# A change to a kernel

A Trainium2 kernel in raw Bass. Each change is traced through the code before it is run; then its result is given, and at the end why.

## The inputs

From the reference program:

~~~python
kernel_name = 'mk_gps_d1_gnn_r8_8b9cd9'
~~~

The reference program's inputs, by name, type and shape:

~~~text
x: float32 [6250, 512]
src: int32 [100000]
dst: int32 [100000]
L0_gnn_W_self: float32 [512, 512]
L0_gnn_W_neigh: float32 [512, 512]
L0_gnn_bias: float32 [512]
L0_gnn_gamma: float32 [512]
L0_gnn_beta: float32 [512]
L0_mix_w_qkv: float32 [1536, 512]
L0_mix_w_out: float32 [512, 512]
L0_mix_b_out: float32 [512]
L0_ffn_gate_w: float32 [8, 512]
L0_ffn_gate_b: float32 [8]
L0_ffn_sw1: float32 [2, 256, 512]
L0_ffn_sb1: float32 [2, 256]
L0_ffn_sw2: float32 [2, 512, 256]
L0_ffn_sb2: float32 [2, 512]
L0_ffn_rw1: float32 [8, 256, 512]
L0_ffn_rb1: float32 [8, 256]
L0_ffn_rw2: float32 [8, 512, 256]
L0_ffn_rb2: float32 [8, 512]
~~~

## The kernel

This version passes the check below. Parts that the changes do not touch are left out, as marked.

~~~python
from contextlib import ExitStack
import concourse.bass as bass
from concourse import mybir
ALU = mybir.AluOpType
ACT = mybir.ActivationFunctionType
AX_X = mybir.AxisListType.X
F32 = mybir.dt.float32
F16 = mybir.dt.float16
I32 = mybir.dt.int32
U32 = mybir.dt.uint32
RMAX = bass.bass_isa.ReduceOp.max
N, D = 6250, 512
E_EDGES = 100000
T = 125
NT = N // T
G = 2
NG = NT // G
GT = G * T
KC = D // 128
SLOTS = 17
SPAN = SLOTS * 128
EPAD = E_EDGES + SPAN
EP, EC = 125, E_EDGES // 125
NE, FE = 8, 256
NS = 2
FC = (NS + NE) * FE // 128
CH = 256
CAP = -(-N // CH) * CH
MINS = -(-2 * N // CH)
MAXS = 2 * N // CH + 2 * NE
T16 = T // 16 * 16
SPLIT = 9
NEWTON = 3
HID = (NS + NE) * FE
EPS = 1e-5
XS = 2048.0
QS = 16384.0
KVQ, SN, W1, W2, GW, HB, MH = range(7)
PER2 = FC // KC
def gps_layer_kernel(nc, x, edges, dst_flat, w_kv, w_q, w_sn, w_out, w_gate, w_1, w_2, b_1, b_2, rows, gate_b, out):
    table = nc.dram_tensor("table", [N, 2 * D], F16).ap()
    xnt = nc.dram_tensor("xnt", [NG, 128, 2 * KC * GT], F16).ap()
    x2d = nc.dram_tensor("x2d", [NG, 128, G * D], F32).ap()
    table2 = nc.dram_tensor("table2", [N, 2 * D], F16).ap()
    x2t = nc.dram_tensor("x2t", [NG, 128, 2 * KC * GT], F16).ap()
    slots = nc.dram_tensor("slots", [NE * CAP, 1], I32).ap()
    yd = nc.dram_tensor("yd", [MAXS * CH, D], F32).ap()
    with ExitStack() as ctx:
        def sb(name, shape, dt):
            return ctx.enter_context(nc.sbuf_tensor(name, shape, dt))
        names = """
            dst_in kvq_in sn_in w1_in w2_in small_in rows_in wout_in
            consts iota_set ident_set
            mx_done mx_all mx_scale w_conv_hi w_conv_lo
            edge_cast edge_viol edge_cnt edge_sum edge_step sched_set
            x_in0 x_in1 ln_step ln_var ln_rs ln_out
            xn_hi xn_lo tab_out0 tab_out1 xt_ps xt_hi xt_lo xt_out
            k_ps k_neg v_ps k_exp k_relu v_sb kf ksum_add ctx_ps
            ksum_ps m_ps ctx_sb ksum_sb kinv_set beta_set mf_set mf_max mh_all mh_scale mh_hi mh_done
            xt_in xg_in q_ps q_neg q_exp q_relu q_phi q_u den_ps q_den q_rec q_hat q_hi q_lo
            e_in gathered_a gathered_b onehot onehot_cnt deg_step ring_in agg_half agg_ps agg_end mean_sb
            mt_ps mt_hi mt_lo h_ps h_sb h_step h_gam h_res xb att_ps x2_sb z_step
            tn_sb tn_hi tn_lo tt_ps tt_sb gate_ps gate_dve gate_exp pos_ps
            rows2_out x2t_out x2_out scat slots_out disp_set yd_pos pos_set x2_pad cnt_ps cnt_step sched2_set
            b2_in ix_in g_in ct_ps ct_act ct_dve ch_ps c_gelu c_hi c_lo cp_ps y_sb y_st
            sb2_in sb2_sum dt_in0 dt_in1 dx_in0 dx_in1 yi_set yg_in0 yg_in1 d_f1 d_gelu d_hi d_lo d_f2 d_y d_res d_out0 d_out1
        """.split()
        sem = {n: ctx.enter_context(nc.semaphore(n)) for n in names}
        def pair(name):
            return [sem[name + "0"], sem[name + "1"]]
        Wsn = sb("Wsn", [128, 2, 8, D], F16)
        Wq = sb("Wq", [128, 2, KC, D], F16)
        Mh = sb("Mh", [128, 2, KC, D], F16)
        Wff = sb("Wff", [128, 2 * KC, 2, HID], F16)
        Wg = sb("Wg", [128, 2, KC, NE], F16)
        wgf = sb("wgf", [128, KC * NE], F32)
        b1 = sb("b1", [128, FC], F32)
        bias_bc = sb("bias_bc", [128, D], F32)
        gamma_bc = sb("gamma_bc", [128, D], F32)
        beta_bc = sb("beta_bc", [128, D], F32)
# ... lines 81 to 96 left out
        after = ohs[0:T, 0:2 * 3 * 2 * NT].bitcast(F32).rearrange("p (r n) -> p r n", r=3)
# ... lines 98 to 124 left out
        before = sb("before", [T, NE], F16)
        place = sb("place", [T, 2, NE], F32)
        placed = sb("placed", [T, 2, 2, NE], F32)
        posf = sb("posf", [T, 2, 2], F32)
        posi = sb("posi", [T, 2, 2], I32)
        tok = sb("tok", [T, 2], I32)
        eoff = sb("eoff", [128, NE], F32)
        wk = sb("wk", [T, NT, 2], F32)
        pos_all = sb("pos_all", [128, NT, 2], I32)
        pos = pos_all[0:T]
        yi = [sb(f"yi{b}", [128, 4], I32) for b in range(2)]
        wcur = [sb(f"wcur{b}", [T, 4], F32) for b in range(2)]
        tri16 = sb("tri16", [128, 128], F16)
        ident16 = sb("ident16", [128, 128], F16)
        ones16w = sb("ones16w", [128, 128], F16)
        idx = sb("idx", [128, 2], I32)
        sched2 = sb("sched2", [T, 16], I32)
        RING = SLOTS * 2 * D // 2
        region1 = sb("region1", [128, RING], F32)
        ring = region1[:, :].bitcast(F16).rearrange("p (s n) -> p s n", s=SLOTS)
        at = [0]
        def carve(region, n, dt=F32, parts=128):
            words = n if dt == F32 else n // 2
            v = region[0:parts, at[0]:at[0] + words]
            at[0] += words
            assert at[0] <= region.shape[1]
            return v if dt == F32 else v.bitcast(dt)
        xa = [carve(region1, D, parts=T) for _ in range(2)]
        xn = [carve(region1, D, parts=T) for _ in range(2)]
        tab = [carve(region1, 2 * D, F16, T) for _ in range(2)]
        xT = carve(region1, 2 * KC * GT, F16).rearrange("p (s k n) -> p s k n", s=2, k=KC)
# ... lines 156 to 206 left out
        bank = [ctx.enter_context(nc.psum_tensor(f"bank{b}", [128, 512], F32)) for b in range(8)]
        def two(b):
            return bank[b][:, 0:2 * GT].rearrange("p (c n) -> p c n", c=2)
        def four(b):
            return bank[b][:, 0:KC * T].rearrange("p (c n) -> p c n", c=KC)
        def parts16(b, n):
            return bank[b][:, :].bitcast(F16).rearrange("p (s k n) -> p s k n", s=2, k=KC)[:, :, :, 0:n]
        def both(j):
            return slice(j * T, (j + 1) * T)
        def w1(part, k, f):
            return Wff[:, k, part, f]
        def w2(part, f):
            return Wff[:, KC + f // PER2, part, f % PER2 * D:(f % PER2 + 1) * D]
# ... lines 220 to 229 left out
        NW = len(wlist)
        FF = NW - 2 * KC
        order = [FF, 0, FF + 1, 1, FF + 2, 2] + list(range(FF + 3, NW))
        wmm = nc.tensor.matmul
        def three(ps, xh, xl, wh, wl, first, last):
            wmm(ps, xh, wh, start=first, stop=False)
            wmm(ps, xh, wl, start=False, stop=False)
            return wmm(ps, xl, wh, start=False, stop=last)
        def past(i):
            return not isinstance(i, int) or i > 0
        def of(eng, value):
            return value if isinstance(value, int) else eng.to_reg(value)
        block = ctx.enter_context(nc.Block())
        @block.sync
        def _(sp):
# ... lines 245 to 258 left out
            def nodes(i):
                for j in range(G):
                    if past(i):
                        sp.wait_ge(sem["ln_out"], 2 * i + j - 1)
                    sp.dma_start(xa[j], x[bass.ds(i * GT + j * T, T), :]).then_inc(pair("x_in")[j], 16)
            nodes(0)
            with sp.Fori(1, NG) as i:
                nodes(i)
            def edge_steps(g, j):
# ... lines 268 to 271 left out
                with sp.Fori(lo, hi) as r:
                    later = (r - lo + 63) // 64 & 1
                    halves, rows = sp.to_reg(r + 1), sp.to_reg(later * r + 1)
                    sp.wait_ge(sem["agg_half"], halves)
                    sp.wait_ge(sem["ring_in"], rows)
                    off = nc.s_assert_within((first + (r - lo) * SPAN) * 2, 0, 2 * E_EDGES,
                                              skip_runtime_bounds_check_because="a tile has edges / SPAN steps, rounded up")
                    sp.dma_start(ebuf[j][:], edges[bass.ds(off, 2 * SPAN)].rearrange("(p q) -> p q", p=128)).then_inc(sem["e_in"], 16)
            sp.wait_ge(sem["sched_set"], 1)
            edge_steps(0, 0)
# ... lines 282 to 285 left out
            def load_xt(i):
                if past(i):
                    sp.wait_ge(sem["h_ps"], 2 * i)
                sp.dma_start(xTg.rearrange("p s k n -> p (s k n)"), xnt[bass.ds(i, 1), :, :].rearrange("a p n -> (a p) n")).then_inc(sem["xt_in"], 16)
            def load_x(i):
                if past(i):
                    sp.wait_ge(sem["h_res"], 2 * i)
                sp.dma_start(xg, x[bass.ds(i * GT, GT), :].rearrange("(j p) n -> p j n", j=G)).then_inc(sem["xg_in"], 16)
            def store_x2(i):
                sp.wait_ge(sem["x2_sb"], 2 * i + 2)
                sp.dma_start(x2d[bass.ds(i, 1), :, :].rearrange("a p n -> (a p) n"), x2_all.rearrange("p j n -> p (j n)")).then_inc(sem["x2_out"], 16)
            def store_normalised(i):
                sp.wait_ge(sem["tn_hi"], 2 * i + 2)
                sp.wait_ge(sem["tn_lo"], 2 * i + 2)
                sp.dma_start(table2[bass.ds(i * GT, GT), :].rearrange("(j p) n -> p j n", j=G), tab2).then_inc(sem["rows2_out"], 16)
                sp.wait_ge(sem["tt_sb"], 2 * i + 2)
                sp.dma_start(x2t[bass.ds(i, 1), :, :].rearrange("a p n -> (a p) n"), tT.rearrange("p s k n -> p (s k n)")).then_inc(sem["x2t_out"], 16)
            def group(i, prev, nxt):
                if nxt is not None:
                    edge_steps(nxt, 0)
                if nxt is not None:
                    edge_steps(nxt, 1)
                if prev is not None:
                    store_normalised(prev)
                if nxt is not None:
                    load_xt(nxt)
                    load_x(nxt)
                store_x2(i)
# ... lines 314 to 316 left out
            load_x(0)
            group(0, None, 1)
            with sp.Fori(1, NG - 1) as i:
                group(i, i - 1, i + 1)
            group(NG - 1, NG - 2, None)
            store_normalised(NG - 1)
            sp.wait_ge(sem["agg_end"], NT)
            for e in range(NE):
                sp.dma_start(b2bc[:, e, :], b_2[e:e + 1, :].partition_broadcast(128)).then_inc(sem["b2_in"], 16)
            sp.wait_ge(sem["sched2_set"], 1)
            sp.wait_ge(sem["scat"], 64 * NG)
            for e in range(NE):
                lo = sp.value_load(sched2[0:1, e:e + 1], min_val=2 * e, max_val=400) if e else 0
                hi = sp.value_load(sched2[0:1, e + 1:e + 2], min_val=2 * e + 2, max_val=400)
                if e == 0:
                    sp.dma_start(idx[:], slots[0:CH, :].rearrange("(p c) o -> p (c o)", p=128)).then_inc(sem["ix_in"], 16)
                with sp.Fori(lo if e else 1, hi) as r:
                    sp.wait_ge(sem["g_in"], r * 32)
                    off = nc.s_assert_within((r - lo) * CH + e * CAP, e * CAP, (e + 1) * CAP - CH,
                                              skip_runtime_bounds_check_because="an expert has tokens / CH steps, rounded up")
                    sp.dma_start(idx[:], slots[bass.ds(off, CH), :].rearrange("(p c) o -> p (c o)", p=128)).then_inc(sem["ix_in"], 16)
            sp.wait_ge(sem["x2_out"], 16 * NG)
            sp.wait_ge(sem["rows2_out"], 16 * NG)
            sp.wait_ge(sem["x2t_out"], 16 * NG)
            for k in range(NS):
                sp.dma_start(sb2[:, k, :], b_2[NE + k:NE + k + 1, :].partition_broadcast(T)).then_inc(sem["sb2_in"], 16)
            def load_turned(i, b, used=True):
                if used:
                    sp.wait_ge(sem["d_f1"], 2 * i - 2)
                sp.dma_start(tTd[b].rearrange("p s k n -> p (s k n)"), x2t[bass.ds(i, 1), :, :].rearrange("a p n -> (a p) n")).then_inc(pair("dt_in")[b], 16)
            def load_x2(i, b, used=True):
                if used:
                    sp.wait_ge(sem["d_res"], 2 * i - 2)
                sp.dma_start(acc[b].rearrange("p j n -> p (j n)"), x2d[bass.ds(i, 1), :, :].rearrange("a p n -> (a p) n")).then_inc(pair("dx_in")[b], 16)
            def store(i, b):
                sp.wait_ge(sem["d_res"], 2 * i + 2)
                rows = out[bass.ds(i * GT, GT), :].rearrange("(j p) n -> p j n", j=G)
                sp.dma_start(rows[0:T16], res[b][0:T16]).then_inc(pair("d_out")[b], 16)
                sp.dma_start(rows[T16:T], res[b][T16:T]).then_inc(pair("d_out")[b], 16)
            for b in range(2):
                load_turned(b, b, False)
                load_x2(b, b, False)
            with sp.Fori(0, (NG - 3) // 2) as m:
                for b in range(2):
                    store(2 * m + b, b)
                    load_x2(2 * m + b + 2, b)
                    load_turned(2 * m + b + 2, b)
            store(NG - 3, 0)
            load_x2(NG - 1, 0)
            load_turned(NG - 1, 0)
            store(NG - 2, 1)
            store(NG - 1, 0)
            sp.wait_ge(sem["d_out0"], 32 * (NG // 2 + 1))
            sp.wait_ge(sem["d_out1"], 32 * (NG // 2))
        @block.gpsimd
        def _(pool):
            pool.memset(ident[:], 0.0).then_inc(sem["ident_set"], 1)
            pool.memset(blk[:], 0.0).then_inc(sem["ident_set"], 1)
            pool.wait_ge(sem["ident_set"], 2)
            pool.affine_select(out=ident[:], in_=ident[:], compare_op=ALU.not_equal, fill=1.0, base=0,
                               pattern=[[-1, 128]], channel_multiplier=1).then_inc(sem["ident_set"], 1)
            for h in range(2):
                pool.wait_ge(sem["ident_set"], 3 + h)
                pool.memset(blk[64 * h:64 * h + 64, 64 * h:64 * h + 64], 1.0).then_inc(sem["ident_set"], 1)
            pool.wait_ge(sem["ident_set"], 5)
# ... lines 382 to 387 left out
            pool.wait_ge(sem["disp_set"], 1)
            pool.dma_start(slots.rearrange("(p c) o -> p (c o)", p=128), no_nodes).then_inc(sem["slots_out"], 16)
            pool.wait_ge(sem["mx_all"], 1)
            pool.partition_all_reduce(ma[:, 0:6], mg[:, 0:6], 128, RMAX).then_inc(sem["mx_all"], 1)
            def tabs(i):
                for j in range(G):
                    pool.wait_ge(sem["ln_var"], 2 * i + j + 1)
                    pool.tensor_tensor(rs[:, j, :], vs[:, j, :], half[0:T, :], ALU.pow).then_inc(sem["ln_rs"], 1)
                for j in range(G):
                    pool.wait_ge(sem["xn_lo"], 2 * i + j + 1)
                    pool.dma_start(table[bass.ds(i * GT + j * T, T), :], tab[j]).then_inc(pair("tab_out")[j], 16)
            def sums(i):
                for j in range(G):
                    pool.wait_ge(sem["kf"], 2 * i + j + 1)
                    pool.wait_ge(sem["ksum_add"], 2 * i + j + 1)
                    pool.tensor_tensor(kacc, kacc, kf[j], ALU.add).then_inc(sem["ksum_add"], 1)
            def xt_store(i):
                for j in range(G):
                    pool.wait_ge(sem["xt_lo"], 2 * i + j + 1)
                pool.dma_start(xnt[bass.ds(i, 1), :, :].rearrange("a p n -> (a p) n"), xT.rearrange("p s k n -> p (s k n)")).then_inc(sem["xt_out"], 16)
            pool.wait_ge(sem["w_conv_hi"], NW + 1)
            pool.wait_ge(sem["w_conv_lo"], NW + 1)
            pool.dma_start(yd[MINS * CH:MAXS * CH, :].rearrange("(p r) (h n) -> p (r h) n", p=128, h=2),
                           no_nodes.bitcast(F32)[:, None, 0:D // 2].broadcast_to([128, (MAXS - MINS) * CH // 128 * 2, D // 2])).then_inc(sem["slots_out"], 16)
            pool.memset(kacc, 0.0).then_inc(sem["ksum_add"], 1)
            tabs(0)
# ... lines 414 to 424 left out
            def gathers(g, j):
# ... lines 426 to 428 left out
                with pool.Fori(lo, hi) as r:
                    edges_in, rows_free = pool.to_reg((r + 1) * 16), pool.to_reg(r + 1)
                    pool.wait_ge(sem["consts"], 1)
                    pool.wait_ge(sem["e_in"], edges_in)
                    pool.wait_ge(sem["agg_half"], rows_free)
                    for s in range(SPLIT):
                        pool.indirect_dma_start(
                            out=ring[:, s, :], out_offset=None, in_=table,
                            in_offset=bass.IndirectOffsetOnAxis(ap=ebuf[j][:, 2 * s:2 * s + 1].bitcast(U32), axis=0),
                        ).then_inc(sem["gathered_a"], 16)
                    pool.wait_ge(sem["consts"], 1)
                    pool.wait_ge(sem["agg_ps"], rows_free)
                    for s in range(SPLIT, SLOTS):
                        pool.indirect_dma_start(
# ... lines 443 to 445 left out
            def dispatch(i):
                placed_in = of(pool, GATE_STEPS * i + 17)
                pool.wait_ge(sem["consts"], 1)
                pool.wait_ge(sem["gate_dve"], placed_in)
                for j in range(G):
                    for k in range(2):
                        pool.indirect_dma_start(
                            out=slots, out_offset=bass.IndirectOffsetOnAxis(ap=posi[:, j, k:k + 1].bitcast(U32), axis=0),
                            in_=tok[:, j:j + 1], in_offset=None,
                        ).then_inc(sem["scat"], 16)
            def residual(i):
                pool.wait_ge(sem["xg_in"], 16 * (i + 1))
                pool.tensor_tensor(xg, xg, beta_bc[0:T, None, :].broadcast_to([T, G, D]), ALU.add).then_inc(sem["xb"], 1)
# ... lines 459 to 467 left out
            gathers(1, 1)
            residual(1)
            gathers(2, 0)
            gathers(2, 1)
            with pool.Fori(2, NG - 1) as i:
                residual(i)
                gathers(i + 1, 0)
                dispatch(i - 2)
                gathers(i + 1, 1)
            residual(NG - 1)
            dispatch(NG - 3)
            dispatch(NG - 2)
            dispatch(NG - 1)
            pool.wait_ge(sem["agg_end"], NT)
            pool.wait_ge(sem["rows2_out"], 16 * NG)
            def rows_of(r):
                rows_free = of(pool, 2 * r)
                pool.wait_ge(sem["consts"], 1)
                if past(r):
                    pool.wait_ge(sem["ct_ps"], rows_free)
                for c in range(2):
                    pool.indirect_dma_start(
                        out=tg[:, c, :], out_offset=None, in_=table2,
                        in_offset=bass.IndirectOffsetOnAxis(ap=idx[:, c:c + 1].bitcast(U32), axis=0),
                    ).then_inc(sem["g_in"], 16)
            pool.wait_ge(sem["sched2_set"], 1)
            total = pool.value_load(sched2[0:1, NE:NE + 1], min_val=2 * NE, max_val=400)
            pool.wait_ge(sem["ix_in"], 16)
            rows_of(0)
            with pool.Fori(1, total) as r:
                list_in = pool.to_reg((r + 1) * 16)
                pool.wait_ge(sem["consts"], 1)
                pool.wait_ge(sem["ix_in"], list_in)
                rows_of(r)
            rows_of(total)
            all_out = pool.to_reg(total * 16 + 16)
            pool.wait_ge(sem["consts"], 1)
            pool.wait_ge(sem["y_st"], all_out)
            pool.wait_ge(sem["x2_out"], 16 * NG)
            pool.wait_ge(sem["x2t_out"], 16 * NG)
            def chosen_rows(i, b, used=True):
                if used:
                    pool.wait_ge(sem["d_y"], 4 * i - 4)
                pool.tensor_copy(yi[b][:], pos_all[:, bass.ds(2 * i, 2), :].rearrange("p j k -> p (j k)")).then_inc(sem["yi_set"], 1)
                pool.tensor_copy(wcur[b][:], wk[:, bass.ds(2 * i, 2), :].rearrange("p j k -> p (j k)")).then_inc(sem["yi_set"], 1)
                slots_in = of(pool, 2 * i + 2)
                pool.wait_ge(sem["consts"], 1)
                pool.wait_ge(sem["yi_set"], slots_in)
                for j in range(G):
                    for k in range(2):
                        pool.indirect_dma_start(
                            out=yr[b][:, j, k, :], out_offset=None, in_=yd,
                            in_offset=bass.IndirectOffsetOnAxis(ap=yi[b][:, 2 * j + k:2 * j + k + 1].bitcast(U32), axis=0),
                        ).then_inc(pair("yg_in")[b], 16)
# ... lines 522 to 530 left out
        def _(act):
# ... lines 532 to 538 left out
            act.activation(Wg[:, 0].rearrange("p k n -> p (k n)"), wgf[:], ACT.Copy, scale=sg[:, GW:GW + 1]).then_inc(sem["w_conv_hi"], 1)
            def hi(i):
                for j in range(G):
                    act.wait_ge(sem["ln_out"], 2 * i + j + 1)
                    if past(i):
                        act.wait_ge(pair("tab_out")[j], 16 * i)
                    act.activation(tab[j][:, 0:D], xn[j], ACT.Copy).then_inc(sem["xn_hi"], 1)
            def features(i):
                for j in range(G):
                    act.wait_ge(sem["k_neg"], 2 * i + j + 1)
                    if past(i):
                        act.wait_ge(sem["kf"], 2 * i + j - 1)
                    act.activation(kr[j], bank[2 + j][0:T, :], ACT.Relu, scale=sv[0:T, S_KV:S_KV + 1]).then_inc(sem["k_relu"], 1)
                    act.activation(ke[j], ke[j], ACT.Exp).then_inc(sem["k_exp"], 1)
                    act.wait_ge(sem["v_ps"], 2 * i + j + 1)
                    act.wait_ge(sem["ctx_ps"], 2 * i + 1)
                    act.activation(vf[j], bank[4 + j][0:T, :], ACT.Copy, scale=sv[0:T, S_KV:S_KV + 1]).then_inc(sem["v_sb"], 1)
            def hi_t(i):
                for j in range(G):
                    act.wait_ge(sem["xt_ps"], 2 * i + j + 1)
                    if past(i):
                        act.wait_ge(sem["v_ps"], 2 * i + j - 1)
                    if past(i):
                        act.wait_ge(sem["xt_out"], 16 * i)
                    act.activation(xT[:, 0, :, both(j)], four(j), ACT.Copy).then_inc(sem["xt_hi"], 1)
# ... lines 564 to 576 left out
            def split_normalised(i):
                for j in range(G):
                    act.wait_ge(sem["tn_sb"], 2 * i + j + 1)
                    if past(i):
                        act.wait_ge(sem["rows2_out"], 16 * i)
                        act.wait_ge(sem["tt_ps"], 2 * i)
                    act.activation(tab2[:, j, 0:D], tn[:, j, :], ACT.Copy).then_inc(sem["tn_hi"], 1)
            def turned(i):
                for j in range(G):
                    act.wait_ge(sem["tt_ps"], 2 * i + j + 1)
                    if past(i):
                        act.wait_ge(sem["gate_ps"], 2 * i)
                        act.wait_ge(sem["x2t_out"], 16 * i)
                    act.activation(tT[:, :, :, both(j)], parts16(j, T), ACT.Copy).then_inc(sem["tt_sb"], 1)
            def gate(i):
                act.wait_ge(sem["gate_dve"], GATE_STEPS * i + 6)
                if past(i):
                    act.wait_ge(sem["gate_dve"], GATE_STEPS * (i - 1) + 11)
                for j in range(G):
                    act.activation(ge[:, j, :], gl[:, j, :], ACT.Exp, bias=gs[:, j, 0:1], accum_out=gs[:, j, 1:2]).then_inc(sem["gate_exp"], 1)
                    act.activation(ew[:, j, :], g8[:, j, 0:2], ACT.Exp, bias=gs[:, j, 0:1]).then_inc(sem["gate_exp"], 1)
# ... lines 598 to 637 left out
            act.wait_ge(sem["agg_end"], NT)
            act.wait_ge(sem["sched2_set"], 1)
            def turned_rows(r):
                act.wait_ge(sem["ct_ps"], 2 * r + 1)
                if past(r):
                    act.wait_ge(sem["ch_ps"], r)
                act.activation(tTc[:, :, :, 0:128], parts16(2, 128), ACT.Copy).then_inc(sem["ct_act"], 1)
            def step(e, r):
                act.wait_ge(sem["ch_ps"], r + 1)
                if past(r):
                    act.wait_ge(sem["c_lo"], r)
                for c in range(2):
                    f = 2 * (NS + e) + c
                    act.activation(gelc[:, c, :], bank[0][:, c * CH:(c + 1) * CH], ACT.Gelu, bias=b1[:, f:f + 1],
                                   scale=sv[:, S_W1:S_W1 + 1]).then_inc(sem["c_gelu"], 1)
                turned_rows(r + 1)
                act.wait_ge(sem["c_gelu"], 2 * r + 2)
                if past(r):
                    act.wait_ge(sem["cp_ps"], 2 * r + 1)
                act.activation(hTc[:, 0], gelc, ACT.Copy, scale=sg[:, HB:HB + 1]).then_inc(sem["c_hi"], 1)
            def store_rows(n):
                act.wait_ge(sem["y_sb"], 2 * n + 3)
                off = nc.s_assert_within((n - 1) * CH, 0, (MAXS - 1) * CH,
                                          skip_runtime_bounds_check_because="there are no more than MAXS steps")
                act.dma_start(yd[bass.ds(off, CH), :].rearrange("(p c) n -> p c n", p=128), ysb).then_inc(sem["y_st"], 16)
            turned_rows(0)
            for e in range(NE):
# ... lines 665 to 684 left out
                        act.wait_ge(sem["d_f2"], 2 * i)
                    act.activation(hTd[e][:, 0], geld[e], ACT.Copy, scale=sg[:, HB:HB + 1]).then_inc(sem["d_hi"], 1)
            act.wait_ge(sem["x2_out"], 16 * NG)
            act.wait_ge(sem["rows2_out"], 16 * NG)
            act.wait_ge(sem["x2t_out"], 16 * NG)
            shared(0)
            with act.Fori(1, NG) as i:
                shared(i)
        @block.tensor
        def _(pe):
            pe.wait_ge(sem["consts"], 8)
            pe.wait_ge(sem["ident_set"], 6)
            wmm(bank[6][:, :], zeros16[0:1, 0:128], zeros16[0:1, :], start=True, stop=False, skip_group_check=True).then_inc(sem["ctx_ps"], 1)
            pe.wait_ge(sem["w_conv_hi"], NW + 1)
            pe.wait_ge(sem["w_conv_lo"], NW + 1)
            for name, start in (("ring_in", 1), ("agg_half", 1), ("agg_ps", 1), ("cp_ps", 1), ("y_sb", 3), ("y_st", 16)):
                pe.nop().then_inc(sem[name], start)
            def turn(i):
                for j in range(G):
                    pe.wait_ge(sem["ln_out"], 2 * i + j + 1)
                    if past(i):
                        pe.wait_ge(sem["xt_lo"], 2 * i + j - 1)
                    for k in range(KC):
                        last = pe.transpose(four(j)[:, k, :], xn[j][:, k * 128:(k + 1) * 128], ident[0:T, 0:T])
                    last.then_inc(sem["xt_ps"], 1)
            def keys_values(i):
                for j in range(G):
                    pe.wait_ge(sem["xt_hi"], 2 * i + j + 1)
                    pe.wait_ge(sem["xt_lo"], 2 * i + j + 1)
                    if past(i):
                        pe.wait_ge(sem["k_neg"], 2 * i + j - 1)
# ... lines 716 to 723 left out
            def context(i):
                for j in range(G):
                    pe.wait_ge(sem["kf"], 2 * i + j + 1)
                    pe.wait_ge(sem["v_sb"], 2 * i + j + 1)
                    for p in range(KC):
                        c = slice(128 * p, 128 * p + 128)
                        last = wmm(bank[6][:, c], vf[j][:, c], kf[j][:, c], start=False, stop=False, skip_group_check=True)
                    last.then_inc(sem["ctx_ps"], 1)
# ... lines 732 to 752 left out
            def aggregate(g, j):
# ... lines 754 to 760 left out
                with pe.Fori(lo, hi) as r:
# ... lines 762 to 764 left out
                    for s in range(SLOTS):
                        if s == SPLIT:
                            pe.wait_ge(sem["gathered_b"], (r + 1) * (16 * (SLOTS - SPLIT)))
                        for part in range(2):
                            last = wmm(bank[6][0:T, :], oh[:, s, :], ring[:, s, part * D:(part + 1) * D],
                                       start=False, stop=False, skip_group_check=True)
                            if s == SPLIT and part == 0:
                                last.then_inc(sem["ring_in"], 1)
                        if s == SPLIT - 1:
                            last.then_inc(sem["agg_half"], 1)
                    last.then_inc(sem["agg_ps"], 1)
                wmm(bank[6][0:T, 0:1], zeros16[0:1, 0:T], zeros16[0:1, 0:1], start=False, stop=True, skip_group_check=True).then_inc(sem["agg_end"], 1)
            def turn_normalised(i):
                for j in range(G):
                    pe.wait_ge(sem["tn_hi"], 2 * i + j + 1)
                    pe.wait_ge(sem["tn_lo"], 2 * i + j + 1)
                    pe.wait_ge(sem["x2_sb"], 2 * i + j + 1)
                    for part in range(2):
                        for k in range(KC):
                            c = part * D + k * 128
                            last = pe.transpose(parts16(j, T)[:, part, k, :], tab2[:, j, c:c + 128], ident16[0:T, 0:T])
                    last.then_inc(sem["tt_ps"], 1)
            def gate(i):
                pe.wait_ge(sem["tt_sb"], 2 * i + 2)
                for j in range(G):
                    for k in range(KC):
                        last = three(bank[2][0:T, 8 * j:8 + 8 * j], tT[:, 0, k, both(j)], tT[:, 1, k, both(j)],
                                     Wg[:, 0, k, :], Wg[:, 1, k, :], k == 0, k == KC - 1)
                    last.then_inc(sem["gate_ps"], 1)
            def places(i):
                pe.wait_ge(sem["gate_dve"], GATE_STEPS * i + 9)
                for j in range(G):
                    ps = bank[3][0:T, 8 * j:8 + 8 * j]
                    wmm(ps, tri16[0:T, 0:T], chosen[:, j, :], start=True, stop=False)
                    if j:
                        wmm(ps, ones16w[0:T, 0:T], chosen[:, 0, :], start=False, stop=False)
                    last = wmm(ps, ones16w[0:T, 0:T], before[:], start=False, stop=True)
                last.then_inc(sem["pos_ps"], 1)
# ... lines 803 to 864 left out
            aggregate(0, 1)
            group(0, None, 1)
            group(1, 0, 2)
            with pe.Fori(2, NG - 1) as i:
                group(i, i - 1, i + 1)
            group(NG - 1, NG - 2, None)
            turn_normalised(NG - 1)
            pe.wait_ge(sem["gate_dve"], GATE_STEPS * (NG - 2) + 12)
            gate(NG - 1)
            places(NG - 1)
            pe.wait_ge(sem["gate_dve"], GATE_STEPS * NG)
            wmm(bank[2][0:T, 0:NE], ones16w[0:T, 0:T], before[:], start=True, stop=True).then_inc(sem["cnt_ps"], 1)
            pe.wait_ge(sem["sched2_set"], 1)
            def turn_rows(r):
                pe.wait_ge(sem["g_in"], (r + 1) * 32)
                if past(r):
                    pe.wait_ge(sem["ct_act"], r)
                    pe.wait_ge(sem["ct_dve"], r)
                for c in range(2):
                    for part in range(2):
                        for k in range(KC):
                            f = part * D + k * 128
                            last = pe.transpose(parts16(2 + c, 128)[:, part, k, :], tg[:, c, f:f + 128], ident16[:, :])
                    last.then_inc(sem["ct_ps"], 1)
            def hidden(e, r):
                pe.wait_ge(sem["ct_act"], r + 1)
                pe.wait_ge(sem["ct_dve"], r + 1)
                if past(r):
                    pe.wait_ge(sem["c_gelu"], 2 * r)
                for c in range(2):
                    f = slice(256 * (NS + e) + 128 * c, 256 * (NS + e) + 128 * c + 128)
                    ps = bank[0][:, c * CH:(c + 1) * CH]
                    for k in range(KC):
                        wmm(ps, w1(0, k, f), tTc[:, 0, k, :], start=(k == 0), stop=False)
                        wmm(ps, w1(0, k, f), tTc[:, 1, k, :], start=False, stop=False)
                        last = wmm(ps, w1(1, k, f), tTc[:, 0, k, :], start=False, stop=(k == KC - 1))
                last.then_inc(sem["ch_ps"], 1)
            def project(e, n):
                pe.wait_ge(sem["c_hi"], n)
                pe.wait_ge(sem["c_lo"], n)
                for j in range(2):
                    pe.wait_ge(sem["y_sb"], 2 * n + j)
                    for c in range(2):
                        f = 2 * (NS + e) + c
                        m = slice(128 * j, 128 * j + 128)
                        last = three(bank[4 + j][:, :], hTc[:, 0, c, m], hTc[:, 1, c, m],
                                     w2(0, f), w2(1, f), c == 0, c == 1)
                    last.then_inc(sem["cp_ps"], 1)
            turn_rows(0)
            for e in range(NE):
# ... lines 915 to 938 left out
            def project_shared(i, b, e):
                pe.wait_ge(sem["d_hi"], 2 * i + e + 1)
                pe.wait_ge(sem["d_lo"], 2 * i + e + 1)
                for j in range(G):
                    if past(i) and e == 0:
                        pe.wait_ge(sem["d_res"], 2 * i - 2)
                    for c in range(2):
                        f = 2 * e + c
                        last = three(bank[2 + 2 * b + j][0:T, :], hTd[e][:, 0, c, both(j)], hTd[e][:, 1, c, both(j)],
                                     w2(0, f), w2(1, f), f == 0, f == 2 * NS - 1)
                    if e == NS - 1:
                        last.then_inc(sem["d_f2"], 1)
            last_rows = pe.value_load(sched2[0:1, NE:NE + 1], min_val=2 * NE, max_val=400)
            pe.wait_ge(sem["ct_act"], last_rows + 1)
            pe.wait_ge(sem["ct_dve"], last_rows + 1)
            pe.wait_ge(sem["c_gelu"], 2 * last_rows)
            hidden_shared(0, 0, 0)
            hidden_shared(0, 0, 1)
# ... lines 957 to 974 left out
        def _(dve):
            tt, ts, stt = dve.tensor_tensor, dve.tensor_scalar, dve.scalar_tensor_tensor
            for t, v in ((ones, 1.0), (ones16, 1.0), (half, -0.5), (tiny, 1e-8), (zeros16, 0.0), (ones16w, 1.0), (mx, 0.0), (before, 0.0)):
                dve.memset(t[:], v).then_inc(sem["consts"], 1)
            dve.memset(no_nodes, 0).then_inc(sem["disp_set"], 1)
            dve.memset(pos_all[:], 0).then_inc(sem["pos_set"], 1)
# ... lines 981 to 1016 left out
            def scales(c0, c1, sm, n):
                ts(ma[:, c0:c1], ma[:, c0:c1], 2.0 ** -40, None, ALU.max).then_inc(sm, 1)
                dve.wait_ge(sm, n + 1)
                ts(mp[:, c0:c1].bitcast(I32), ma[:, c0:c1].bitcast(I32), 0x7F800000, None, ALU.bitwise_and).then_inc(sm, 1)
                dve.wait_ge(sm, n + 2)
                ts(sg[:, c0:c1].bitcast(I32), mp[:, c0:c1].bitcast(I32), -1.0, float((127 + 14 + 127) << 23), ALU.mult, ALU.add).then_inc(sm, 1)
                dve.wait_ge(sm, n + 3)
                ts(si[:, c0:c1].bitcast(I32), sg[:, c0:c1].bitcast(I32), -1.0, float(254 << 23), ALU.mult, ALU.add).then_inc(sm, 1)
                dve.wait_ge(sm, n + 4)
            stt(ma[:, HB:HB + 1], ma[:, W1:W1 + 1], 512.0, ma[:, HB:HB + 1], ALU.mult, ALU.add).then_inc(sem["mx_scale"], 1)
# ... lines 1027 to 1038 left out
            def statistics(i, src):
                for j in range(G):
                    dve.wait_ge(pair("x_in")[j], 16 * (i + 1))
                    dve.bn_stats(st[:, j, :], src[j]).then_inc(sem["ln_step"], 1)
                for j in range(G):
                    stats_in = of(dve, 4 * i + j + 1)
                    dve.wait_ge(sem["consts"], 1)
                    dve.wait_ge(sem["ln_step"], stats_in)
                    dve.bn_aggr(mv[:, j, :], st[:, j, :]).then_inc(sem["ln_step"], 1)
                for j in range(G):
                    dve.wait_ge(sem["ln_step"], 4 * i + 2 + j + 1)
                    ts(vs[:, j, :], mv[:, j, 1:2], EPS, XS ** -2, ALU.add, ALU.mult).then_inc(sem["ln_var"], 1)
# ... lines 1051 to 1057 left out
                    dve.wait_ge(sem["consts"], 1)
# ... lines 1059 to 1071 left out
            def rows_a(i):
                statistics(i, xa)
                for j in range(G):
                    dve.wait_ge(sem["ln_rs"], 2 * i + j + 1)
                    if past(i):
                        dve.wait_ge(sem["xn_hi"], 2 * i + j - 1)
                    if past(i):
                        dve.wait_ge(sem["xt_ps"], 2 * i + j - 1)
                    ts(xn[j], xa[j], mv[:, j, 0:1], rs[:, j, :], ALU.subtract, ALU.mult).then_inc(sem["ln_out"], 1)
                for j in range(G):
                    dve.wait_ge(sem["xn_hi"], 2 * i + j + 1)
                    tt(tab[j][:, D:2 * D], xn[j], tab[j][:, 0:D], ALU.subtract).then_inc(sem["xn_lo"], 1)
            def keys(i):
                for j in range(G):
                    dve.wait_ge(sem["k_ps"], 2 * i + j + 1)
                    ts(ke[j], bank[2 + j][0:T, :], sv[0:T, S_KV:S_KV + 1], 0.0, ALU.mult, ALU.min).then_inc(sem["k_neg"], 1)
                for j in range(G):
                    dve.wait_ge(sem["k_relu"], 2 * i + j + 1)
                    dve.wait_ge(sem["k_exp"], 2 * i + j + 1)
                    dve.wait_ge(sem["ctx_ps"], 2 * i + 1)
                    dve.wait_ge(sem["ksum_add"], 2 * i + 1)
                    tt(kf[j], ke[j], kr[j], ALU.add).then_inc(sem["kf"], 1)
            def counts(i):
                for j in range(G):
                    if past(2 * i + j):
                        dve.wait_ge(sem["edge_cnt"], 2 * i + j)
                    ts(junk[0:EP, :], d_f[0:EP, :], thr[0:EP, bass.ds(2 * i + j + 1, 1)], 0.0, ALU.is_lt, ALU.add,
                       accum_out=cnt[0:EP, bass.ds(2 * i + j + 1, 1)]).then_inc(sem["edge_cnt"], 1)
            def lo_t(i):
                for j in range(G):
                    dve.wait_ge(sem["xt_hi"], 2 * i + j + 1)
                    tt(xT[:, 1, :, both(j)], four(j), xT[:, 0, :, both(j)], ALU.subtract).then_inc(sem["xt_lo"], 1)
# ... lines 1104 to 1113 left out
            CS, ST, EN, KA, KB, U = (row[:, r, :] for r in range(6))
# ... lines 1115 to 1149 left out
                dve.wait_ge(sem["consts"], 1)
# ... lines 1151 to 1153 left out
                    dve.wait_ge(sem["agg_ps"], r + 1)
# ... lines 1155 to 1191 left out
            def means(g, j):
                dve.wait_ge(sem["agg_end"], 2 * g + j + 1)
                ts(dg[:, j, 0:1], bank[7][0:T, 0:1], 1.0, None, ALU.max).then_inc(sem["deg_step"], 1)
                dve.wait_ge(sem["deg_step"], 4 * g + 2 * j + 1)
                dve.reciprocal(dg[:, j, 1:2], dg[:, j, 0:1]).then_inc(sem["deg_step"], 1)
                dve.wait_ge(sem["deg_step"], 4 * g + 2 * j + 2)
                if past(g):
                    dve.wait_ge(sem["mt_ps"], 2 * g)
                ts(mean[:, j, :], bank[6][0:T, :], dg[:, j, 1:2], None, ALU.mult).then_inc(sem["mean_sb"], 1)
            def split_normalised(i):
                for j in range(G):
                    dve.wait_ge(sem["tn_hi"], 2 * i + j + 1)
                    tt(tab2[:, j, D:2 * D], tn[:, j, :], tab2[:, j, 0:D], ALU.subtract).then_inc(sem["tn_lo"], 1)
# ... lines 1205 to 1210 left out
                dve.wait_ge(sem["consts"], 1)
# ... lines 1212 to 1215 left out
                dve.wait_ge(sem["consts"], 1)
# ... lines 1217 to 1324 left out
            CN, KA, KB, SH = (row2[:, r, :] for r in range(4))
# ... lines 1326 to 1355 left out
            dve.tensor_copy(sched2[:, 0:NE + 1], a[:, 0:NE + 1]).then_inc(sem["sched2_set"], 1)
            dve.wait_ge(sem["agg_end"], NT)
            dve.wait_ge(sem["b2_in"], 16 * NE)
            dve.wait_ge(sem["sched2_set"], 1)
            def turned_rows(r):
                dve.wait_ge(sem["ct_ps"], 2 * r + 2)
                if past(r):
                    dve.wait_ge(sem["ch_ps"], r)
                dve.tensor_copy(tTc[:, :, :, 128:256], parts16(3, 128)).then_inc(sem["ct_dve"], 1)
            def made(e, n):
                for j in range(2):
                    dve.wait_ge(sem["cp_ps"], 2 * n + j)
                    dve.wait_ge(sem["y_st"], n * 16)
                    stt(ysb[:, j, :], bank[4 + j][:, :], sv[:, S_W2:S_W2 + 1], b2bc[:, e, :], ALU.mult, ALU.add).then_inc(sem["y_sb"], 1)
            def low(r):
                dve.wait_ge(sem["c_hi"], r + 1)
                stt(hTc[:, 1], gelc, sg[:, HB:HB + 1], hTc[:, 0], ALU.mult, ALU.subtract).then_inc(sem["c_lo"], 1)
# ... lines 1373 to 1414 left out
GATE_STEPS = 19
NORM_STEPS = 6 + 3 * NEWTON
def kernel(**inputs):
# ... lines 1418 to 1421 left out
    def by_rows(w):
        r, n = w.shape
        return np.ascontiguousarray(w.reshape(r // 128, 128, n).transpose(1, 0, 2).reshape(128, -1))
# ... lines 1425 to 1448 left out
    args = [nc.dram_tensor(k, v.shape, mybir.dt.from_np(v.dtype), kind="ExternalInput").ap() for k, v in arrays.items()]
    args.append(nc.dram_tensor("out", [N, D], F32, kind="ExternalOutput").ap())
# ... lines 1451 to 1454 left out
~~~

## The check

Each version is built for the chip and then run in the instruction-level simulator with its race detector on. The run must end, and the outputs must be finite and agree with the reference within bounds. A version can fail by a data race, a semaphore race, a deadlock, NaN or inf, wrong values, a read of memory that it has not written, or a refusal by the build. The simulator fills memory that was never written with NaN and refuses most reads of bytes that still belong to an earlier tile.

## Change 1, to the kernel above

~~~diff
--- before.py
+++ after.py
@@ -62,7 +62,7 @@
             mt_ps mt_hi mt_lo h_ps h_sb h_step h_gam h_res xb att_ps x2_sb z_step
             tn_sb tn_hi tn_lo tt_ps tt_sb gate_ps gate_dve gate_exp pos_ps
             rows2_out x2t_out x2_out scat slots_out disp_set yd_pos pos_set x2_pad cnt_ps cnt_step sched2_set
-            b2_in ix_in g_in ct_ps ct_act ct_dve ch_ps c_gelu c_hi c_lo cp_ps y_sb y_st
+            b2_in ix_in g_in ix_taken rows_landed ct_ps ct_act ct_dve ch_ps c_gelu c_hi c_lo cp_ps y_sb y_st
             sb2_in sb2_sum dt_in0 dt_in1 dx_in0 dx_in1 yi_set yg_in0 yg_in1 d_f1 d_gelu d_hi d_lo d_f2 d_y d_res d_out0 d_out1
         """.split()
         sem = {n: ctx.enter_context(nc.semaphore(n)) for n in names}
@@ -137,7 +137,7 @@
         tri16 = sb("tri16", [128, 128], F16)
         ident16 = sb("ident16", [128, 128], F16)
         ones16w = sb("ones16w", [128, 128], F16)
-        idx = sb("idx", [128, 2], I32)
+        idx = sb("idx", [128, 4], I32)
         sched2 = sb("sched2", [T, 16], I32)
         RING = SLOTS * 2 * D // 2
         region1 = sb("region1", [128, RING], F32)
@@ -329,12 +329,23 @@
                 lo = sp.value_load(sched2[0:1, e:e + 1], min_val=2 * e, max_val=400) if e else 0
                 hi = sp.value_load(sched2[0:1, e + 1:e + 2], min_val=2 * e + 2, max_val=400)
                 if e == 0:
-                    sp.dma_start(idx[:], slots[0:CH, :].rearrange("(p c) o -> p (c o)", p=128)).then_inc(sem["ix_in"], 16)
+                    sp.dma_start(idx[:, 0:2], slots[0:CH, :].rearrange("(p c) o -> p (c o)", p=128)).then_inc(sem["ix_in"], 16)
                 with sp.Fori(lo if e else 1, hi) as r:
-                    sp.wait_ge(sem["g_in"], r * 32)
+                    taken, landed = sp.to_reg(r), sp.to_reg(r + 1)
+                    sp.wait_ge(sem["sched2_set"], 1)
+                    sp.wait_ge(sem["ix_taken"], taken)
+                    sp.wait_ge(sem["rows_landed"], landed)
                     off = nc.s_assert_within((r - lo) * CH + e * CAP, e * CAP, (e + 1) * CAP - CH,
                                               skip_runtime_bounds_check_because="an expert has tokens / CH steps, rounded up")
-                    sp.dma_start(idx[:], slots[bass.ds(off, CH), :].rearrange("(p c) o -> p (c o)", p=128)).then_inc(sem["ix_in"], 16)
+                    turn = nc.s_assert_within((r & 1) * 2, 0, 2, skip_runtime_bounds_check_because="r & 1 is 0 or 1")
+                    sp.dma_start(idx[:, bass.ds(turn, 2)], slots[bass.ds(off, CH), :].rearrange("(p c) o -> p (c o)", p=128)).then_inc(sem["ix_in"], 16)
+            for n in range(2):
+                taken, landed = sp.to_reg(hi + n), sp.to_reg(hi + n + 1)
+                sp.wait_ge(sem["sched2_set"], 1)
+                sp.wait_ge(sem["ix_taken"], taken)
+                sp.wait_ge(sem["rows_landed"], landed)
+                turn = nc.s_assert_within((hi + n & 1) * 2, 0, 2, skip_runtime_bounds_check_because="r & 1 is 0 or 1")
+                sp.dma_start(idx[:, bass.ds(turn, 2)], slots[0:CH, :].rearrange("(p c) o -> p (c o)", p=128)).then_inc(sem["ix_in"], 16)
             sp.wait_ge(sem["x2_out"], 16 * NG)
             sp.wait_ge(sem["rows2_out"], 16 * NG)
             sp.wait_ge(sem["x2t_out"], 16 * NG)
@@ -358,12 +369,12 @@
                 load_x2(b, b, False)
             with sp.Fori(0, (NG - 3) // 2) as m:
                 for b in range(2):
+                    load_turned(2 * m + b + 2, b)
                     store(2 * m + b, b)
                     load_x2(2 * m + b + 2, b)
-                    load_turned(2 * m + b + 2, b)
+            load_turned(NG - 1, 0)
             store(NG - 3, 0)
             load_x2(NG - 1, 0)
-            load_turned(NG - 1, 0)
             store(NG - 2, 1)
             store(NG - 1, 0)
             sp.wait_ge(sem["d_out0"], 32 * (NG // 2 + 1))
@@ -480,29 +491,35 @@
             dispatch(NG - 1)
             pool.wait_ge(sem["agg_end"], NT)
             pool.wait_ge(sem["rows2_out"], 16 * NG)
-            def rows_of(r):
-                rows_free = of(pool, 2 * r)
-                pool.wait_ge(sem["consts"], 1)
-                if past(r):
-                    pool.wait_ge(sem["ct_ps"], rows_free)
+            def rows_of(r, turn):
                 for c in range(2):
+                    rows_free = of(pool, 2 * r - 1 + c)
+                    pool.wait_ge(sem["consts"], 1)
+                    if past(r):
+                        pool.wait_ge(sem["ct_ps"], rows_free)
                     pool.indirect_dma_start(
                         out=tg[:, c, :], out_offset=None, in_=table2,
-                        in_offset=bass.IndirectOffsetOnAxis(ap=idx[:, c:c + 1].bitcast(U32), axis=0),
+                        in_offset=bass.IndirectOffsetOnAxis(ap=idx[:, 2 * turn + c:2 * turn + c + 1].bitcast(U32), axis=0),
                     ).then_inc(sem["g_in"], 16)
             pool.wait_ge(sem["sched2_set"], 1)
             total = pool.value_load(sched2[0:1, NE:NE + 1], min_val=2 * NE, max_val=400)
             pool.wait_ge(sem["ix_in"], 16)
-            rows_of(0)
-            with pool.Fori(1, total) as r:
-                list_in = pool.to_reg((r + 1) * 16)
-                pool.wait_ge(sem["consts"], 1)
-                pool.wait_ge(sem["ix_in"], list_in)
-                rows_of(r)
-            rows_of(total)
+            pool.nop().then_inc(sem["ix_taken"], 1)
+            rows_of(0, 0)
+            with pool.Fori(1, (total + 1) // 2 + 1) as m:
+                for turn in (1, 0):
+                    r = 2 * m - turn
+                    list_in = pool.to_reg((r + 1) * 16)
+                    pool.wait_ge(sem["consts"], 1)
+                    pool.wait_ge(sem["ix_in"], list_in)
+                    pool.nop().then_inc(sem["ix_taken"], 1)
+                    rows_of(r, turn)
             all_out = pool.to_reg(total * 16 + 16)
             pool.wait_ge(sem["consts"], 1)
             pool.wait_ge(sem["y_st"], all_out)
+            last_in = pool.to_reg((total + 1) // 2 * 64 + 32)
+            pool.wait_ge(sem["consts"], 1)
+            pool.wait_ge(sem["g_in"], last_in)
             pool.wait_ge(sem["x2_out"], 16 * NG)
             pool.wait_ge(sem["x2t_out"], 16 * NG)
             def chosen_rows(i, b, used=True):
@@ -697,7 +714,7 @@
             wmm(bank[6][:, :], zeros16[0:1, 0:128], zeros16[0:1, :], start=True, stop=False, skip_group_check=True).then_inc(sem["ctx_ps"], 1)
             pe.wait_ge(sem["w_conv_hi"], NW + 1)
             pe.wait_ge(sem["w_conv_lo"], NW + 1)
-            for name, start in (("ring_in", 1), ("agg_half", 1), ("agg_ps", 1), ("cp_ps", 1), ("y_sb", 3), ("y_st", 16)):
+            for name, start in (("ring_in", 1), ("agg_half", 1), ("agg_ps", 1), ("cp_ps", 1), ("y_sb", 3), ("y_st", 16), ("rows_landed", 2)):
                 pe.nop().then_inc(sem[name], start)
             def turn(i):
                 for j in range(G):
@@ -877,6 +894,7 @@
             pe.wait_ge(sem["sched2_set"], 1)
             def turn_rows(r):
                 pe.wait_ge(sem["g_in"], (r + 1) * 32)
+                pe.nop().then_inc(sem["rows_landed"], 1)
                 if past(r):
                     pe.wait_ge(sem["ct_act"], r)
                     pe.wait_ge(sem["ct_dve"], r)
~~~

### Trace

1. Hunks in order.
- Names: semaphores `ix_taken` and `rows_landed` are added.
- `idx` goes from [128, 2] to [128, 4] int32, so 8 more bytes per partition.
- SP list loop: list 0 goes to `idx[:, 0:2]`. List r goes to columns 2*(r&1), behind `ix_taken >= r` and `rows_landed >= r+1`. The wait `g_in >= 32r` goes. Two more lists, hi and hi+1, are added.
- SP last phase: `load_turned` moves in front of `store`.
- Pool: `rows_of(r, turn)` waits `ct_ps >= 2r-1+c` per half. The loop is unrolled by two, nops increment `ix_taken`, and a closing `g_in` wait is added.
- PE: `rows_landed` starts at 2, and `turn_rows` adds one after its `g_in` wait.

2. Space and names. covers space and names: the name list held 146 semaphores and now holds 148. The 8 bytes are small. All columns of `idx` read by Pool are written first: list 0 fills 0:2 and list 1 fills 2:4. `hi + n & 1` parses as (hi+n)&1, so the start is 0 or 2, and start plus 2 is at most 4. These are plain SP DMAs into all 128 partitions along dim 0, with two contiguous int32 per partition, within the tensor.

3. Can a list overwrite indices that a gather still reads? List r uses the slot of list r-2. SP needs `rows_landed >= r+1`. PE starts it at 2, and the nop in `turn_rows(k)` brings it to k+3. So r+1 needs `turn_rows(r-2)`, where PE had already met `g_in >= (r-1)*32`.
- r=1: needs 2, present from the start; slot 1 is fresh.
- r=2: needs 3, after `turn_rows(0)` saw g_in 32; gather 0 has read slot 0.
- r=10: needs 11, after `turn_rows(8)` saw 288.
The nop is a sequencer instruction and would be no completion signal for PE's matmuls. Here it only reports that a preceding wait on the DMA semaphore passed, and that wait precedes it in the same stream. No overwrite arises.

4. Can `ix_in` be filled by two DMAs in flight? The Trainium skill's page on DMA warns that two in flight on one semaphore can meet a wait early. SP waits `ix_taken >= r` before list r. Pool raises it to r only after `ix_in >= 16r`: at first `pool.wait_ge(sem["ix_in"], 16)` then the nop gives 1; for r=1, 32 then 2. Hence list r-1 has fully landed before list r is issued. One list is in flight at a time.

5. The same question for `g_in`. Gather r, c=0 needs `ct_ps >= 2r-1`; c=1 needs 2r. PE raises `ct_ps` to 2r-1 with half 0 of step r-1, after it met `g_in >= 32r`. So all earlier gathers had landed. PE then waits 32(r+1), which needs both halves of r in full. For r=1: c=0 on ct_ps 1, c=1 on ct_ps 2, PE waits for 64. No other gather can supply those 64.

6. Does the weaker `ct_ps` wait expose `tg`? `last.then_inc(sem["ct_ps"], 1)` sits inside `for c`, on the last transpose reading `tg[:, c]`. PE matmuls complete in order. Count 2r-1 frees half 0 and 2r frees half 1, and each gather writes only its own half. With r=0 the value -1 is never used, since `past(0)` is false.

7. Pool's last trips. Top m is (total+1)//2.
- total=30: m runs 1..15, r=1..30, equal to the old 0..total.
- total=31: m runs 1..16, r=1..32, one extra gather, r=total+1.
Is the extra one fed? It needs `ix_in >= 33*16`; SP loads 31 lists (0..30), then 31 and 32, making 33. It needs ct_ps 63 and 64; the carried-over `ct_act >= last_rows + 1` wait and ACT's `turned_rows(r + 1)` point to PE turning 0..total, giving 2*32=64. The PE loop lines are left out (part of the `hidden` calls), but rows r+1 are needed by the printed ACT step.

8. SP's two extra lists. n=0: `ix_taken >= total`, met once Pool took list total-1; `rows_landed >= total+1`, met by `turn_rows(total-2)`. n=1: `ix_taken >= total+1`, met when Pool took list total; `rows_landed >= total+2`, met by `turn_rows(total-1)`. Neither needs anything SP does later. For even total the list total+1 is loaded and never read; it touches only `idx`, and its slot's gather total-1 has ended. Its indices come from `slots[0:CH]`, which was initialised and scattered before `scat >= 64*NG`.

9. Does the closing count fit? Gathers number 2*((total+1)//2)+1. Times 32 this is (total+1)//2*64+32, exactly `last_in`. For 30: 992; for 31: 1056. No hang, and Pool writes `yr` only after the extra gather.

10. Could other phase-D buffers lie over `tg` while the extra odd gather is landing? SP's `tTd` and `acc` loads could already, in the passing version, be issued with only `g_in >= 32(total-1)` known, beside live gathers; the new gate is later. `yr` follows `last_in` on Pool, and results that need its rows follow too. `geld` and `hTd` are not so chained: PE enters `hidden_shared` after `ct_act` of total+1. Their carving is in lines 156 to 206, left out, so an overlap cannot be shown or excluded.

11. The SP reorder. `load_turned(i, b)` waits `d_f1 >= 2i-2`: i=2 needs 2, i=13 needs 24, i=24 needs 46, all counts of group i-2, whose reads of `tTd[b]` have ended. Can it block `store(i-2)` in a cycle? d_f1 of group i-2 needs its own `dt_in`, issued one round before. PE's printed `project_shared` wait for group i-1 needs `d_res` through i-3, and all loads and stores up to i-3 precede on SP. Even if an earlier projection waits on `d_res`, it does not need store i-2. `hidden_shared` is left out; its `d_f1` producer is two per group by the carried-over waits. No cycle shows. Loads run 2..23 in m=0..10, then 24; 25 groups are covered.

12. New register waits on SP follow `sched2_set`, matching Pool's pattern of a satisfied wait before a register wait. `total` is at least 16, so the loop bound is positive. Increments to `rows_landed` come only from PE and to `ix_taken` only from Pool, so no two engines can jointly meet a wait.

13. Weighing: no fault follows from the printed lines. The riskiest new access is SP's write of list r over slot r&1, closed by `pe.wait_ge(sem["g_in"], (r + 1) * 32)` ahead of the `rows_landed` nop. What remains is the extra gather for an odd total over an unseen layout, a possible data race. The forecast is a pass.

Verdict before the run: it passes the check (chance of passing: 81 in 100).

### Result

The version passed the check. It also gave the right result on a Trainium2 chip.

## Why change 1 passed

A near version failed with a data race:

~~~text
RaceCondition: Single-core race (core 0)
WRITE(region1) without proper synchronization with prior op WRITE(region1) that updates g_in to 1936, but this WRITE only waited on g_in >= 1920. Both are SDMA packets (numbered per (queue, engine) ring, over the whole run, in the order their producers registered them): prior is packets on SWDGE queue 0 (qPoolDynamic) engines 0,1,2,3,4,5,6,7,8,9,10,11,12,13,14,15 (#1147 on engine 0); current is packets on SWDGE queue 0 (qPoolDynamic) engines 0,1,2,3,4,5,6,7,8,9,10,11,12,13,14,15 (#1149 on engine 0): same ring (engine 0), but no packet from #1147 up to (not including) #1149 carries DMB or WB, a [cut]
[cut]
~~~

From that version to this one:

~~~diff
--- before.py
+++ after.py
@@ -518,4 +518,7 @@
             pool.wait_ge(sem["consts"], 1)
             pool.wait_ge(sem["y_st"], all_out)
+            last_in = pool.to_reg((total + 1) // 2 * 64 + 32)
+            pool.wait_ge(sem["consts"], 1)
+            pool.wait_ge(sem["g_in"], last_in)
             pool.wait_ge(sem["x2_out"], 16 * NG)
             pool.wait_ge(sem["x2t_out"], 16 * NG)
~~~

Unrolling Pool's loop by two adds a gather whenever `total` is odd: `r` then reaches total+1, and PE never turns those rows, so no PE wait covers their landing. With `total` = 59, `pool.Fori(1, (total + 1) // 2 + 1)` runs m = 1..30 and r = 1..60. PE's `turn_rows(59)` waits for 60*32 = 1920. Gather 60 then brings `g_in` to 1936 and 1952.

The near version went from `pool.wait_ge(sem["y_st"], all_out)` to the next phase without waiting for it. Its message names exactly that gap: a prior write of `region1` that updates `g_in` to 1936, and a later one that had waited only for 1920. The values fit total = 59. The later write is likely the first gather into `yr`, two packets on, after the half that ends at 1952.

The added lines wait for (59+1)//2*64+32 = 1952 = 61*32, all 61 gathers. The deciding rule is in the message and in the Trainium skill's page on DMA: two DMAs that write the same bytes are not ordered by sharing a queue and engine; a wait for the full semaphore count orders them. In the kernel before the change, `rows_of(total)` was the last gather; ACT's `turned_rows(r + 1)` and `y_st` chained its landing to Pool.

The trace in hindsight. The forecast was right. Step 9 decided it: it counted the gathers and matched them to `last_in`, after step 7 found the extra gather for an odd total. Step 13 named the `idx` slot as the riskiest access, while the near version shows the unturned gather was. Steps 7, 10 and 11 leaned on left-out lines: the PE loop, the carving of lines 156 to 206, and `hidden_shared`. The message places both racing writes in `region1`, and the pass settles the doubt of step 10 for this input, as far as the simulator's race detector sees. An even `total` is not run.

To carry over. When a loop of gathers is unrolled so that it may run one trip past what the consumer reads, check for a wait on the full DMA count of that extra trip before its region is written again.
